# Feed-forward normalisation redistributed between GpSimd and the Vector engine, with the side work of the first three MLP chunks rescheduled on Vector, Scalar and Tensor

A Trainium2 kernel in raw Bass, reviewed for correctness before it was run.

## The reference

~~~python
import numpy as np
import jax
import jax.numpy as jnp
def _softmax(x, axis=-1):
    return jax.nn.softmax(x, axis=axis)
def _gelu(x):
    return jax.nn.gelu(x, approximate=True)
def _silu(x):
    return jax.nn.silu(x)
def _sigmoid(x):
    return jax.nn.sigmoid(x)
def _layernorm(x, axis=-1, eps=1e-05):
    m = jnp.mean(x, axis=axis, keepdims=True)
    v = jnp.var(x, axis=axis, keepdims=True)
    return (x - m) / jnp.sqrt(v + eps)
def _scatter_add(tgt, idx, src, axis=0):
    return tgt.at[idx].add(src)
def _segment_sum(src, seg, n):
    return jax.ops.segment_sum(src, seg, n)
kernel_name = 'mk_macaron_d1_jaxref_r4_05bff1'
def setup_inputs(seed: int=0):
    np.random.seed(seed)
    _w = jnp.asarray
    def _L0_attn_setup():
        import jax, jax.numpy as jnp
        import numpy as np
        B, T, D_MODEL = (2, 256, 256)
        H, DEPTH = (8, 5)
        DH = D_MODEL // H
        key = jax.random.key(seed)
        k_x, k_wp, k_bp, k_wv, k_wo = jax.random.split(key, 5)
        x = jax.random.normal(k_x, (B, T, D_MODEL), dtype=jnp.float32)
        Wp = jax.random.normal(k_wp, (D_MODEL, H * DEPTH), dtype=jnp.float32) * 0.02
        bp = jnp.zeros((H * DEPTH,), dtype=jnp.float32)
        Wv = jax.random.normal(k_wv, (D_MODEL, D_MODEL), dtype=jnp.float32) * 0.02
        Wo = jax.random.normal(k_wo, (D_MODEL, D_MODEL), dtype=jnp.float32) * 0.02
        return {'x': x, 'Wp': Wp, 'bp': bp, 'Wv': Wv, 'Wo': Wo}
    _L0_attn_in = _L0_attn_setup()
    def _L0_ffn_setup():
        import math
        import jax, jax.numpy as jnp
        import numpy as np
        HIDDEN = 256
        INTER = 1024
        EXPERTS = 8
        B, T = (4, 512)
        EPS = 1e-12
        CAP_FACTOR = 1.0
        MIN_CAP = 4
        def layer_norm(x, g, b, eps=EPS):
            m = jnp.mean(x, axis=-1, keepdims=True)
            v = jnp.var(x, axis=-1, keepdims=True)
            return (x - m) * jax.lax.rsqrt(v + eps) * g + b
        def top1_gate(x, wg, capacity):
            logits = x @ wg
            gates = jax.nn.softmax(logits, axis=-1)
            E = wg.shape[-1]
            idx = jnp.argmax(gates, axis=-1)
            mask1 = jax.nn.one_hot(idx, E, dtype=gates.dtype)
            locations = jnp.cumsum(mask1, axis=0) - mask1
            mask1 = mask1 * (locations < capacity).astype(gates.dtype)
            gates1_s = jnp.sum(gates * mask1, axis=-1)
            loc_s = jnp.sum(locations * mask1, axis=-1).astype(jnp.int32)
            loc_oh = jax.nn.one_hot(loc_s, capacity, dtype=gates.dtype)
            combine = gates1_s[:, None, None] * mask1[:, :, None] * loc_oh[:, None, :]
            dispatch = jax.lax.stop_gradient((combine > 0).astype(x.dtype))
            return (combine, dispatch)
        key = jax.random.key(seed)
        ks = jax.random.split(key, 8)
        s = 0.02
        return {'x': jax.random.normal(ks[0], (B, T, HIDDEN), jnp.float32), 'attn_nw': jnp.ones((HIDDEN,), jnp.float32), 'attn_nb': jnp.zeros((HIDDEN,), jnp.float32), 'wg': jax.random.normal(ks[1], (HIDDEN, EXPERTS), jnp.float32) * s, 'inter_w': jax.random.normal(ks[2], (EXPERTS, HIDDEN, INTER), jnp.float32) * s, 'inter_b': jnp.zeros((EXPERTS, INTER), jnp.float32), 'output_w': jax.random.normal(ks[3], (EXPERTS, INTER, HIDDEN), jnp.float32) * s, 'output_b': jnp.zeros((EXPERTS, HIDDEN), jnp.float32), 'res_inter_w': jax.random.normal(ks[4], (HIDDEN, INTER), jnp.float32) * s, 'res_inter_b': jnp.zeros((INTER,), jnp.float32), 'res_output_w': jax.random.normal(ks[5], (INTER, HIDDEN), jnp.float32) * s, 'res_output_b': jnp.zeros((HIDDEN,), jnp.float32), 'res_coef': jax.random.normal(ks[6], (HIDDEN, 2), jnp.float32) * s}
    _L0_ffn_in = _L0_ffn_setup()
    _d = {'L0_attn_x': _L0_attn_in['x'], 'L0_attn_Wp': _L0_attn_in['Wp'], 'L0_attn_bp': _L0_attn_in['bp'], 'L0_attn_Wv': _L0_attn_in['Wv'], 'L0_attn_Wo': _L0_attn_in['Wo'], 'L0_ffn_attn_nw': _L0_ffn_in['attn_nw'], 'L0_ffn_attn_nb': _L0_ffn_in['attn_nb'], 'L0_ffn_wg': _L0_ffn_in['wg'], 'L0_ffn_inter_w': _L0_ffn_in['inter_w'], 'L0_ffn_inter_b': _L0_ffn_in['inter_b'], 'L0_ffn_output_w': _L0_ffn_in['output_w'], 'L0_ffn_output_b': _L0_ffn_in['output_b'], 'L0_ffn_res_inter_w': _L0_ffn_in['res_inter_w'], 'L0_ffn_res_inter_b': _L0_ffn_in['res_inter_b'], 'L0_ffn_res_output_w': _L0_ffn_in['res_output_w'], 'L0_ffn_res_output_b': _L0_ffn_in['res_output_b'], 'L0_ffn_res_coef': _L0_ffn_in['res_coef']}
    _x0 = _d['L0_attn_x']
    _d['L0_attn_x'] = jax.random.normal(jax.random.fold_in(jax.random.key(seed), 1), (2, 2048, 256), dtype=_x0.dtype)
    del _x0
    return _d
def reference(L0_attn_x, L0_attn_Wp, L0_attn_bp, L0_attn_Wv, L0_attn_Wo, L0_ffn_attn_nw, L0_ffn_attn_nb, L0_ffn_wg, L0_ffn_inter_w, L0_ffn_inter_b, L0_ffn_output_w, L0_ffn_output_b, L0_ffn_res_inter_w, L0_ffn_res_inter_b, L0_ffn_res_output_w, L0_ffn_res_output_b, L0_ffn_res_coef):
    def _L0_attn_ref(x, Wp, bp, Wv, Wo):
        import jax, jax.numpy as jnp
        import numpy as np
        B, T, D_MODEL = (2, 256, 256)
        H, DEPTH = (8, 5)
        DH = D_MODEL // H
        Bx, Tx, d = x.shape
        paths = jax.nn.sigmoid(x @ Wp + bp)
        paths = paths.reshape(Bx, Tx, H, DEPTH).transpose(0, 2, 1, 3)
        pq = paths[:, :, :, None, :]
        pk = paths[:, :, None, :, :]
        agree = pq * pk + (1.0 - pq) * (1.0 - pk)
        sim = jnp.cumprod(agree, axis=-1).sum(axis=-1) / DEPTH
        mask = jnp.triu(jnp.ones((Tx, Tx), dtype=bool), k=1)
        sim = jnp.where(mask[None, None], -jnp.inf, sim)
        attn = jax.nn.softmax(sim, axis=-1)
        V = (x @ Wv).reshape(Bx, Tx, H, DH).transpose(0, 2, 1, 3)
        ctx = jnp.einsum('bhqk,bhkd->bhqd', attn, V)
        ctx = ctx.transpose(0, 2, 1, 3).reshape(Bx, Tx, d)
        return ctx @ Wo
    def _L0_ffn_ref(x, attn_nw, attn_nb, wg, inter_w, inter_b, output_w, output_b, res_inter_w, res_inter_b, res_output_w, res_output_b, res_coef):
        import math
        import jax, jax.numpy as jnp
        import numpy as np
        HIDDEN = 256
        INTER = 1024
        EXPERTS = 8
        B, T = (4, 512)
        EPS = 1e-12
        CAP_FACTOR = 1.0
        MIN_CAP = 4
        def layer_norm(x, g, b, eps=EPS):
            m = jnp.mean(x, axis=-1, keepdims=True)
            v = jnp.var(x, axis=-1, keepdims=True)
            return (x - m) * jax.lax.rsqrt(v + eps) * g + b
        def top1_gate(x, wg, capacity):
            logits = x @ wg
            gates = jax.nn.softmax(logits, axis=-1)
            E = wg.shape[-1]
            idx = jnp.argmax(gates, axis=-1)
            mask1 = jax.nn.one_hot(idx, E, dtype=gates.dtype)
            locations = jnp.cumsum(mask1, axis=0) - mask1
            mask1 = mask1 * (locations < capacity).astype(gates.dtype)
            gates1_s = jnp.sum(gates * mask1, axis=-1)
            loc_s = jnp.sum(locations * mask1, axis=-1).astype(jnp.int32)
            loc_oh = jax.nn.one_hot(loc_s, capacity, dtype=gates.dtype)
            combine = gates1_s[:, None, None] * mask1[:, :, None] * loc_oh[:, None, :]
            dispatch = jax.lax.stop_gradient((combine > 0).astype(x.dtype))
            return (combine, dispatch)
        Bx, Tx, M = x.shape
        S = Bx * Tx
        E = wg.shape[-1]
        capacity = max(MIN_CAP, math.ceil(S / E * CAP_FACTOR))
        residual = x.reshape(S, M)
        attn_out = layer_norm(residual, attn_nw, attn_nb)
        combine, dispatch = top1_gate(attn_out, wg, capacity)
        dispatched = jnp.einsum('sec,sm->ecm', dispatch, attn_out)
        h = jax.nn.gelu(jnp.einsum('ecm,emi->eci', dispatched, inter_w) + inter_b[:, None, :], approximate=True)
        expert_out = jnp.einsum('eci,eim->ecm', h, output_w) + output_b[:, None, :]
        moe_out = jnp.einsum('sec,ecm->sm', combine, expert_out)
        rh = jax.nn.gelu(attn_out @ res_inter_w + res_inter_b, approximate=True)
        res_mlp_out = rh @ res_output_w + res_output_b
        coef = jax.nn.softmax(attn_out @ res_coef, axis=-1)
        out = res_mlp_out * coef[:, :1] + moe_out * coef[:, 1:]
        out = out + residual
        return out.reshape(Bx, Tx, M)
    x = L0_attn_x
    x = x + 0.5 * _L0_ffn_ref(_layernorm(x, axis=-1), L0_ffn_attn_nw, L0_ffn_attn_nb, L0_ffn_wg, L0_ffn_inter_w, L0_ffn_inter_b, L0_ffn_output_w, L0_ffn_output_b, L0_ffn_res_inter_w, L0_ffn_res_inter_b, L0_ffn_res_output_w, L0_ffn_res_output_b, L0_ffn_res_coef)
    x = x + _L0_attn_ref(_layernorm(x, axis=-1), L0_attn_Wp, L0_attn_bp, L0_attn_Wv, L0_attn_Wo)
    x = x + 0.5 * _L0_ffn_ref(_layernorm(x, axis=-1), L0_ffn_attn_nw, L0_ffn_attn_nb, L0_ffn_wg, L0_ffn_inter_w, L0_ffn_inter_b, L0_ffn_output_w, L0_ffn_output_b, L0_ffn_res_inter_w, L0_ffn_res_inter_b, L0_ffn_res_output_w, L0_ffn_res_output_b, L0_ffn_res_coef)
    return x
_drawn_inputs = setup_inputs
def setup_inputs(seed=0):
    import zlib
    import numpy as np
    out = dict(_drawn_inputs(seed))
    spreads = {'L0_attn_bp': (0.0, 0.8),
     'L0_ffn_attn_nw': (1.0, 0.6),
     'L0_ffn_attn_nb': (0.0, 0.8),
     'L0_ffn_inter_b': (0.0, 0.8),
     'L0_ffn_output_b': (0.0, 0.8),
     'L0_ffn_res_inter_b': (0.0, 0.769),
     'L0_ffn_res_output_b': (0.0, 0.283)}
    factors = {'L0_attn_Wp': 8.0,
     'L0_attn_Wv': 8.0,
     'L0_attn_Wo': 8.0,
     'L0_ffn_wg': 6.76,
     'L0_ffn_inter_w': 8.0,
     'L0_ffn_output_w': 8.0,
     'L0_ffn_res_coef': 5.495}
    for name, (base, spread) in spreads.items():
        noise = np.random.default_rng([zlib.crc32(name.encode()), seed]).standard_normal(out[name].shape)
        drawn = base * np.exp(spread * noise) if base else spread * noise
        out[name] = jnp.asarray(drawn.astype(out[name].dtype))
    for name, factor in factors.items():
        out[name] = (out[name] * factor).astype(out[name].dtype)
    return out
~~~

## The kernel before

This version passed the check below.

Parts that the change does not touch are left out, as marked.

~~~python
from contextlib import ExitStack
from collections import namedtuple
from math import sqrt
import concourse.bass as bass
from concourse import mybir
F32, F32R, F16, I32, U32 = (mybir.dt.float32, mybir.dt.float32r, mybir.dt.float16, mybir.dt.int32,
                            mybir.dt.uint32)
ALU = mybir.AluOpType
ACT = mybir.ActivationFunctionType
AX = mybir.AxisListType.X
P = 128
D = 256
KD = D // P
BATCH, SEQ = 2, 2048
TOKENS = BATCH * SEQ
NT = TOKENS // P
TT = 4
CH = TT * P
NC = TOKENS // CH
INTER = 1024
NK = INTER // P
NE = 8
CAP = TOKENS // NE
assert CAP == CH
NG = NE + 2
LN_EPS, FFN_EPS = 1e-5, 1e-12
H, DEPTH, DH = 8, 5, 32
NF = 2 ** DEPTH
ROW = D + 2
HG = 4
QC = SEQ // CH
MASKED = -30000.0
UP_BANKS = 2
H_RING, HS_RING = 2, 4
AHEAD = 2
EARLY = -1
LATE = (2, 1)
LAST = NC + NE - 1
# ... lines 39 to 43 left out
def macaron(nc, x, Wp, bp, Wv, Wo, nw, nb, wg, inter_w, inter_b, output_w, output_b,
            res_inter_w, res_inter_b, res_output_w, res_output_b, res_coef, out):
    x_tiles = x.rearrange("b (t p) d -> p (b t) d", p=P)
    slots_in = nc.dram_tensor("slots_in", [2 * TOKENS, ROW], F32).ap()
    moe_rows = nc.dram_tensor("moe_rows", [TOKENS + CAP, D], F32).ap()
    with ExitStack() as top:
        def sb(name, shape, dt=F32):
            return top.enter_context(nc.sbuf_tensor(name, shape, dt))
# ... lines 52 to 67 left out
        x_in = [top.enter_context(nc.semaphore(f"x_in{i}")) for i in range(3)]
        w1_in = top.enter_context(nc.semaphore("w1_in"))
# ... lines 70 to 111 left out
def load_x(nc, mem, sp, x_tiles, x_in, c):
    rows = slice(c * TT, (c + 1) * TT)
    sp.dma_start(mem["x_all"][:, rows, :], x_tiles[:, rows, :]).then_inc(x_in[min(c, 2)], 16)
def constants(nc, mem, wg, res_coef, nw, nb, inter_b, res_inter_b, res_inter_w, x_tiles, x_in, w1_in):
    id32, id16, mask16, before16 = mem["id32"], mem["id16"], mem["mask16"], mem["before16"]
    NV = NE * NK + NK + 2 * KD
    with ExitStack() as ctx:
        rows = ctx.enter_context(nc.sbuf_tensor("vec_rows", [NV, P], F32))
        ids = ctx.enter_context(nc.sbuf_tensor("token_ids", [P, NT], I32))
        ranks = ctx.enter_context(nc.sbuf_tensor("rank_ids", [P, NE], I32))
        vec_ps = ctx.enter_context(nc.psum_tensor("vec_ps", [P, NV], F32))
        loaded = ctx.enter_context(nc.semaphore("c_loaded"))
        filled = ctx.enter_context(nc.semaphore("c_filled"))
        made = ctx.enter_context(nc.semaphore("c_made"))
        turned = ctx.enter_context(nc.semaphore("c_turned"))
        block = ctx.enter_context(nc.Block())
        @block.sync
        def _(sp):
            n0 = NE * NK
            load_x(nc, mem, sp, x_tiles, x_in, 0)
            sp.dma_start(rows[0:n0, :], inter_b.rearrange("e (k p) -> (e k) p", p=P)).then_inc(loaded, 16)
            sp.dma_start(rows[n0:n0 + NK, :], res_inter_b.rearrange("(k p) -> k p", p=P)).then_inc(loaded, 16)
            sp.dma_start(rows[n0 + NK:n0 + NK + KD, :], nw.rearrange("(k p) -> k p", p=P)).then_inc(loaded, 16)
            sp.dma_start(rows[n0 + NK + KD:NV, :], nb.rearrange("(k p) -> k p", p=P)).then_inc(loaded, 16)
            with nc.allow_non_contiguous_dma("router weights, once"):
                sp.dma_start(mem["wgc"][:, :, 0:NE], wg.rearrange("(k p) e -> p k e", p=P)).then_inc(loaded, 16)
# ... lines 138 to 166 left out
        def _(pe):
            pe.wait_ge(filled, 6)
            pe.wait_ge(loaded, 96)
            nc.tensor.transpose(vec_ps[:], rows[:], id32[0:NV, 0:NV]).then_inc(turned, 1)
        @block.vector
        def _(dve):
            dve.wait_ge(turned, 1)
            nc.vector.tensor_copy(mem["vecT"][:], vec_ps[:]).then_inc(made, 1)
class Mlp:
    def __init__(self, nc, ctx, sems, tag):
        def sb(name, shape, dt=F32):
            return ctx.enter_context(nc.sbuf_tensor(f"{tag}_{name}", shape, dt))
        def sem(name):
            return sems.enter_context(nc.semaphore(f"{tag}_{name}"))
# ... lines 181 to 184 left out
        self.up_ps = [ctx.enter_context(nc.psum_tensor(f"{tag}_up{i}", [P, CH], F32)) for i in range(UP_BANKS)]
        self.down_ps = [ctx.enter_context(nc.psum_tensor(f"{tag}_down{i}", [P, CH], F32)) for i in range(TT)]
        self.side = [ctx.enter_context(nc.psum_tensor(f"{tag}_side{i}", [P, CH], F32)) for i in range(2)]
# ... lines 188 to 198 left out
    def split_x_lo(self, dve, c, source):
        dve.wait_ge(self.x_hid, c + 1)
        self.nc.vector.tensor_tensor(self.x_lo[:], source, self.x_hi[:], ALU.subtract).then_inc(self.x_split, 1)
    def up(self, pe, c, k, w1_hi, w1_lo, first):
        nc = self.nc
# ... lines 204 to 223 left out
    def split_h(self, dve, c, k, first):
# ... lines 225 to 228 left out
        h, hi, lo = self.h[:, k % H_RING, :], self.h_hi[:, k % HS_RING, :], self.h_lo[:, k % HS_RING, :]
        nc.vector.tensor_tensor(lo, h, hi, ALU.subtract).then_inc(self.h_split, 1)
    def down(self, pe, c, k, w2_hi, w2_lo, first):
        nc = self.nc
# ... lines 233 to 256 left out
def split_sems(ctx, nc, tag, names):
    return {n: ctx.enter_context(nc.semaphore(f"{tag}_{n}")) for n in names.split()}
# ... lines 259 to 261 left out
W_RING, W_AHEAD = 8, 4
class ExpertFeed:
    WEIGHT_CHUNKS = NC // 2
    ROW_CHUNKS = NC // 2 + -(-TT * ROW // (KD * CH))
# ... lines 266 to 277 left out
    def load_half(self, sp, e, half, sem, value):
        HALF = NK // 2
# ... lines 280 to 282 left out
    def load_rows(self, sp, e, waits):
        for sem, value in waits:
            sp.wait_ge(sem, value)
        sp.dma_start(self.rows, self.in_rows[e]).then_inc(self.rows_in, 16)
def ffn_programs(nc, ctx, sems, mem, layer, x_tiles, x_in, res_w1, res_w2, res_b2, inter_w, output_w, output_b, slots_in,
                 moe_rows, out, w1_in):
    last_layer = layer == 1
    NORMED = layer
# ... lines 291 to 294 left out
    def sb(name, shape, dt=F32):
        return ctx.enter_context(nc.sbuf_tensor(f"{tag}_{name}", shape, dt))
# ... lines 297 to 307 left out
    with nc.sbuf_tensor(f"{tag}_y_all", [P, NT, ROW], F32) as y_all:
# ... lines 309 to 336 left out
    eb2_in = [sems.enter_context(nc.semaphore(f"{tag}_eb2_in{i}")) for i in range(2)]
    e_in = [sems.enter_context(nc.semaphore(f"{tag}_e_in{i}")) for i in range(2)]
# ... lines 339 to 342 left out
    w_in = [w1_in] + [sems.enter_context(nc.semaphore(f"{tag}_w_in{i}")) for i in range(1, 3)]
    NB = NE * NK + NK
# ... lines 345 to 347 left out
    def sync(sp):
# ... lines 349 to 356 left out
        for rows, width, done in ((slots_in, ROW, "zeroed"),) + (((moe_rows, D, "moe_zeroed"),) if layer == 0 else ()):
            for i in range(TOKENS // CH):
                sp.dma_start(rows[i * CH:(i + 1) * CH, :].rearrange("(p a) d -> p a d", a=TT),
                             zeros[:, 0:width].unsqueeze(1).to_broadcast([P, TT, width])).then_inc(s[done], 16)
        def store_x(c, at, after=None):
            if last_layer:
                sp.wait_ge(s["updated"], c + 1 if after is None else after)
                sp.dma_start(out[at:at + CH, :].rearrange("(t p) d -> p t d", p=P),
                             x_all[:, c * TT:(c + 1) * TT, :]).then_inc(s["x_out"], 16)
        def load_eb2(e, half):
            sp.dma_start(eb2[:, half, :], output_b[e].rearrange("(a n) -> a n", a=1).to_broadcast([P, D])).then_inc(eb2_in[half], 16)
        HALF = NK // 2
# ... lines 369 to 386 left out
                e = i * 2 + half
                feed.load_rows(sp, e, [(s["e_turned"], e), (s["token_read"], e)])
                feed.load_half(sp, e, 0, s["e_split"], (e - 1) * NK + HALF)
                sp.wait_ge(m.evacuated, first_late + (e - 1))
                load_eb2(e, half)
                feed.load_half(sp, e, 1, s["e_split"], (e - 1) * NK + 2 * HALF)
        if last_layer:
            rows = out[(NC - 1) * CH:NC * CH, :].rearrange("(t p) d -> p t d", p=P)
            sp.wait_ge(s["stored"], 16 * TT * NE)
            sp.dma_start(y[:], rows).then_inc(s["last_in"], 16)
            for half in range(2):
                at = slice(half * TT // 2, (half + 1) * TT // 2)
                sp.wait_ge(s["updated"], NC - 1 + half + 1)
                sp.dma_start(rows[:, at, :], y[:, at, :]).then_inc(s["last_out"], 16)
            sp.wait_ge(s["last_out"], 32)
    def gpsimd(pool):
        nc.gpsimd.memset(zeros[:], 0.0).then_inc(s["zeros_ready"], 1)
        nc.gpsimd.tensor_scalar(y_all[:, :, D], mem["spare"][:], 1.0 - TOKENS, None, ALU.add)
        def norm(a):
            mean, r = mv[:, a % 2, :, 0], rstd[:, a % 2]
            rows = slice(a * TT, (a + 1) * TT)
            if a < NORMED:
                nc.gpsimd.tensor_copy(y_all[:, rows, 0:D], y[:])
            else:
                pool.wait_ge(s["var_ready"], a + 1 - NORMED)
                nc.gpsimd.tensor_tensor(r.rearrange("p a t -> p (a t)"), var[:, a % 2].rearrange("p a t -> p (a t)"),
                                        mem["minus_half"][:], ALU.pow).then_inc(s["rstd_ready"], 1)
                pool.wait_ge(s["rstd_ready"], a + 1 - NORMED)
                for t in range(TT):
                    i = nc.gpsimd.tensor_scalar(y_all[:, a * TT + t, 0:D], x_all[:, a * TT + t, :], mean[:, t:t + 1],
                                                r[:, 1, t:t + 1], ALU.subtract, ALU.mult)
                i.then_inc(s["y_ready"], 1)
            nc.gpsimd.tensor_scalar(lin[:, 0, :], r[:, 0, :], 0.5, 1.0, ALU.mult, ALU.add)
            nc.gpsimd.tensor_tensor(lin[:, 1, :], mean, r[:, 0, :], ALU.mult).then_inc(s["lin_ready"], 1)
            pool.wait_ge(s["lin_ready"], a * 2 + 1)
            nc.gpsimd.tensor_scalar(lin[:, 1, :], lin[:, 1, :], -0.5, None, ALU.mult).then_inc(s["lin_ready"], 1)
            pool.wait_ge(s["lin_ready"], a * 2 + 2)
            for t in range(TT):
                i = nc.gpsimd.tensor_scalar(x_all[:, a * TT + t, :], x_all[:, a * TT + t, :], lin[:, 0, t:t + 1],
                                            lin[:, 1, t:t + 1], ALU.mult, ALU.add)
            i.then_inc(s["x_made"], 1)
        for a in range(NC):
            norm(a)
        pool.wait_ge(s["x_made"], NC)
        pool.wait_ge(s["scatter_ready"], 1)
        pool.wait_ge(s["zeroed"], 16 * (TOKENS // CH))
        for t in range(NT):
            nc.gpsimd.indirect_dma_start(
                out=slots_in, out_offset=bass.IndirectOffsetOnAxis(ap=scatter_at[:, t:t + 1], axis=0),
                in_=y_all[:, t, :], in_offset=None).then_inc(s["scattered"], 16)
        pool.wait_ge(s["scattered"], 16 * NT)
        def give_back(e, first=False):
            if not first:
                pool.wait_ge(s["idled"], e)
            pool.wait_ge(s["to_ready"], e + 1)
            pool.wait_ge(s["done_ready"], e + 1)
            nc.gpsimd.tensor_tensor(pool_idle[:], mem["minus_half"][:, 0:1], mem["minus_half"][:, 0:1],
                                    ALU.mult).then_inc(s["idled"], 1)
            for t in range(TT):
                nc.gpsimd.indirect_dma_start(
                    out=to_rows, out_offset=bass.IndirectOffsetOnAxis(ap=to[:, t:t + 1], axis=0),
                    in_=part[:, t, :], in_offset=None, **how).then_inc(s["stored"], 16)
# ... lines 449 to 457 left out
    def vector(dve, beside=None):
        v = nc.vector
        def stats_of(a):
            if not NORMED and a in (1, 2):
                dve.wait_ge(x_in[a], 16 if a == 1 else 16 * (NC - 2))
            if a >= 2:
                dve.wait_ge(s["x_made"], a - 1)
            n = (a - NORMED) * 2
            for t in range(TT):
                i = v.bn_stats(stats[:, t, :], x_all[:, a * TT + t, :])
            i.then_inc(s["stat_chain"], 1)
            wait_carried(nc, dve, idle[:], s["stat_chain"], n + 1)
            for t in range(TT):
                i = v.bn_aggr(mv[:, a % 2, t, :], stats[:, t, :])
            i.then_inc(s["stat_chain"], 1)
            dve.wait_ge(s["stat_chain"], n + 2)
            v.tensor_scalar(var[:, a % 2, 0, :], mv[:, a % 2, :, 1], LN_EPS, None, ALU.add)
            v.tensor_scalar(var[:, a % 2, 1, :], mv[:, a % 2, :, 1], 1.0 + FFN_EPS, FFN_EPS * LN_EPS, ALU.mult,
                            ALU.add).then_inc(s["var_ready"], 1)
        def logits_of(a):
            dve.wait_ge(s["logits_done"], a + 1)
            v.tensor_copy(logits[:, bass.ds(a * TT, TT), :],
                          m.side[0][:, 0:TT * NG].rearrange("p (t g) -> p t g", g=NG)).then_inc(s["logits_read"], 1)
            dve.wait_ge(s["logits_read"], a + 1)
            v.tensor_tensor(dif[:], logits[:, bass.ds(a * TT, TT), NE], logits[:, bass.ds(a * TT, TT), NE + 1],
                            ALU.subtract).then_inc(s["dif_ready"], 1)
        def mix_of(a):
            dve.wait_ge(s["th_ready"], a + 1)
            v.tensor_scalar(c0[:, bass.ds(a * TT, TT)], th[:], 0.25, 0.25, ALU.mult, ALU.add)
            v.tensor_scalar(c1[:, bass.ds(a * TT, TT)], th[:], -0.25, 0.25, ALU.mult, ALU.add)
        def empty(c, turn):
            if turn > c:
                dve.wait_ge(s["stored"], 16 * TT * NE)
            if turn == 0:
                dve.wait_ge(s["b2_in"], 16)
            dve.wait_ge(m.down_done, turn * NK + NK)
            for t in range(TT):
                i = v.tensor_tensor(part[:, t, :], m.down_ps[t][:, 0:D], b2[:], ALU.add)
            i.then_inc(m.evacuated, 1)
            dve.wait_ge(m.evacuated, turn + 1)
            dve.wait_ge(s["x_made"], c + 1)
            for t in range(TT):
                i = v.scalar_tensor_tensor(x_all[:, c * TT + t, :], part[:, t, :], c0[:, c * TT + t:c * TT + t + 1],
                                           x_all[:, c * TT + t, :], ALU.mult, ALU.add)
            i.then_inc(s["updated"], 1)
        def empty_last():
# ... lines 504 to 508 left out
            for n in range(2):
# ... lines 510 to 513 left out
                for t in range(n * half, (n + 1) * half):
                    x = y[:, t, :] if last_layer else x_all[:, c * TT + t, :]
                    i = v.scalar_tensor_tensor(x, part[:, t, :], c0[:, c * TT + t:c * TT + t + 1], x, ALU.mult, ALU.add)
                i.then_inc(s["updated"], 1)
        def rows_T(c):
            return aT_all[:, NC - 1 - c]
        def mlp(c, beside=None, turn=None):
            turn = c if turn is None else turn
            for k in range(NK):
                if k == NK - 1:
                    dve.wait_ge(s["aT_all_ready"], c + 2)
                    m.split_x_hi(dve, turn + 1, rows_T(c + 1))
                m.split_h(dve, turn, k, turn == 0)
                if k == NK - 1:
                    m.split_x_lo(dve, turn + 1, rows_T(c + 1))
                for f in (beside or {}).get(k, ()):
                    f()
            empty(c, turn)
        def mlp_before_experts(c, beside, after):
            for k in range(NK):
                m.split_h(dve, c, k, False)
                for f in beside.get(k, ()):
                    f()
            dve.wait_ge(s["e_aT_ready"], 1)
            m.split_x_hi(dve, c + 1, aT[:])
            m.split_x_lo(dve, c + 1, aT[:])
            for f in after:
                f()
            empty(c, c)
        def mlp_last(beside):
            for k in range(NK):
                m.split_h(dve, LAST, k, False)
                for f in beside.get(k, ()):
                    f()
            empty_last()
        def norms(c):
            a, b, d = c * 3 + 1, c * 3 + 2, c * 3 + 3
            at = {0: [lambda: logits_of(d - 3), lambda: stats_of(a)], 2: [lambda: mix_of(d - 3)],
                  5: [lambda: logits_of(a)], 6: [lambda: mix_of(a)]}
            if c:
                at[0].insert(0, lambda: mix_of(b - 3))
            if b < NC:
                at[3] = [lambda: stats_of(b)]
                at[7] = [lambda: logits_of(b)]
                at[5].append(lambda: stats_of(d))
            return at
        if not NORMED:
            dve.wait_ge(x_in[0], 16)
            stats_of(0)
        for i, (parts, raw) in enumerate(pieces):
            dve.wait_ge(s["w_hid"], i + 1)
            v.tensor_tensor(parts[1], raw, parts[0], ALU.subtract).then_inc(s["w_split"], 1)
            if i == 0:
                dve.wait_ge(s["aT_all_ready"], 1)
                m.split_x_hi(dve, 0, rows_T(0))
                m.split_x_lo(dve, 0, rows_T(0))
        mlp(0, norms(0))
        chain = [0]
        def link(i):
            chain[0] += 1
            i.then_inc(s["gate"], 1)
            dve.wait_ge(s["gate"], chain[0])
        rank = mem["rank"][:].unsqueeze(1).to_broadcast([P, NT, NE])
        gates = logits[:, :, 0:NE]
        def bc_e(ap):
            return ap.unsqueeze(2).to_broadcast([P, ap.shape[1], NE])
        def choose():
            link(v.tensor_reduce(top[:], gates, AX, ALU.max))
            v.tensor_tensor(lm[:], gates, bc_e(top[:]), ALU.subtract).then_inc(s["lm_ready"], 1)
            link(v.tensor_tensor(eq[:], gates, bc_e(top[:]), ALU.is_equal))
            link(v.tensor_tensor(eq[:], eq[:], rank, ALU.mult))
            link(v.tensor_reduce(best[:], eq[:], AX, ALU.max))
            link(v.tensor_tensor(hot[:], rank, bc_e(best[:]), ALU.is_equal))
            v.tensor_copy(hot16[:], hot[:]).then_inc(s["hot_ready"], 1)
            link(v.tensor_scalar(base[:], best[:], float(-CAP), float(NE * CAP), ALU.mult, ALU.add))
        def place():
            dve.wait_ge(s["counted"], 1)
# ... lines 591 to 593 left out
            link(v.tensor_tensor_scan(incl[:].rearrange(flat), mem["same_expert"][:].rearrange(flat),
                                      m.side[1][:, NE * NT:2 * NE * NT], 0.0, ALU.mult, ALU.add))
            link(v.tensor_tensor(locs[:], incl[:], total, ALU.subtract))
            i = v.tensor_tensor(locs[:], locs[:], before, ALU.add)
            i.then_inc(s["placed"], 1)
# ... lines 599 to 609 left out
        def weigh():
            dve.wait_ge(s["ex_ready"], 1)
            link(v.tensor_reduce(t0[:], ex[:], AX, ALU.add))
            link(v.reciprocal(rec[:], t0[:]))
            v.tensor_tensor(y_all[:, :, D + 1], rec[:], c1[:], ALU.mult).then_inc(s["scatter_ready"], 1)
        def also(at, more):
            return {k: at.get(k, []) + more.get(k, []) for k in set(at) | set(more)}
        mlp(1, norms(1))
# ... lines 618 to 621 left out
        def split_w(e, k):
            HALF = NK // 2
# ... lines 624 to 632 left out
            v.tensor_tensor(ew1[1][:, r, :, :], a1, ew1[0][:, r, :, :], ALU.subtract)
            v.tensor_tensor(ew2[1][:, r, :], a2, ew2[0][:, r, :], ALU.subtract).then_inc(s["e_split"], 1)
        def tokens_of(e):
            dve.wait_ge(feed.rows_in, (e + 1) * 16)
# ... lines 637 to 640 left out
            v.scalar_tensor_tensor(vacant[:], mem["spare"][:, 0:TT], 1.0, vacant[:], ALU.add,
                                   ALU.mult).then_inc(s["token_chain"], 1)
            dve.wait_ge(s["token_chain"], e * 2 + 2)
            v.scalar_tensor_tensor(token[:], marks, -1.0, vacant[:], ALU.add, ALU.add).then_inc(s["token_read"], 1)
        def expert(e, parity, first=False, last=False):
# ... lines 646 to 674 left out
            for t in range(TT):
                i = v.tensor_scalar(part[:, t, :], part[:, t, :], weight_now[:, t:t + 1], None, ALU.mult)
            i.then_inc(s["done_ready"], 1)
        def first_weights(k):
            if k == 0:
                dve.wait_ge(s["scattered"], 16 * NT)
            split_w(0, k)
        mlp_before_experts(first_late - 1, {6: [lambda: first_weights(0)], 7: [lambda: first_weights(1)]},
                           [lambda: first_weights(2), lambda: tokens_of(0), lambda: first_weights(3)])
        expert(0, 0, first=True)
        with dve.Fori(0, NE // 2 - 1) as i:
# ... lines 686 to 690 left out
        mlp_last((beside or {}).get(NC - 1, {}))
    def scalar(act, beside=None):
        def aT_of(a):
            act.wait_ge(s["turned"], a + 1)
            for kd in range(KD):
                i = nc.scalar.activation(aT_all[:, NC - 1 - a, kd, :], m.side[kd][:], ACT.Identity,
                                         bias=shift[kd], scale=gain[kd])
            i.then_inc(s["aT_all_ready"], 1)
        def th_of(a):
            act.wait_ge(s["dif_ready"], a + 1)
            nc.scalar.activation(th[:], dif[:], ACT.Tanh, scale=0.5).then_inc(s["th_ready"], 1)
        def mlp(turn, beside=None):
            for k in range(NK):
                m.gelu(act, turn, k, b1[k], turn == 0)
                for f in (beside or {}).get(k, ()):
                    f()
        def norms(c):
            a, b, d = c * 3 + 1, c * 3 + 2, c * 3 + 3
            at = {2: [lambda: th_of(d - 3)], 4: [lambda: aT_of(a)], 6: [lambda: th_of(a)]}
            if c:
                at[0] = [lambda: th_of(b - 3)]
            if b < NC:
                at[6].append(lambda: aT_of(b))
                at[7] = [lambda: aT_of(d)]
            return at
        def ex_of():
            act.wait_ge(s["lm_ready"], 1)
            nc.scalar.activation(ex[:], lm[:], ACT.Exp).then_inc(s["ex_ready"], 1)
        for i, (parts, raw) in enumerate(pieces):
            act.wait_ge(w_in[i], 16)
            nc.scalar.copy(parts[0], raw).then_inc(s["w_hid"], 1)
            if i == 0:
                aT_of(0)
        mlp(0, norms(0))
        mlp(1, norms(1))
        mlp(2, norms(2))
        mlp(3, {0: [ex_of]})
        for c in range(4, first_late - 1):
            mlp(c)
        def slots_T(e, first=False):
            act.wait_ge(s["e_turned"], e + 1)
            if not first:
                act.wait_ge(m.x_split, e + first_late)
            for kd in range(KD):
                i = nc.scalar.activation(aT[:, kd, :], m.side[kd][:], ACT.Identity, bias=shift[kd], scale=gain[kd])
            i.then_inc(s["e_aT_ready"], 1)
        def expert(e, last=False):
            for k in range(NK):
                m.gelu(act, e + first_late, k, vecT[:, bass.ds(e * NK + k, 1)], False)
                if k == 4 and not last:
                    slots_T(e + 1)
        mlp(first_late - 1, {7: [lambda: slots_T(0, True)]})
        with act.Fori(0, NE - 1) as e:
            expert(e)
# ... lines 745 to 747 left out
    def tensor(pe, beside=None):
        def turn(a):
            if a >= NORMED:
                pe.wait_ge(s["y_ready"], a + 1 - NORMED)
            if a:
                pe.wait_ge(s["aT_all_ready"], a)
                pe.wait_ge(s["dif_ready"], a)
            for kd in range(KD):
                for t in range(TT):
                    rows = y[:, t, :] if a < NORMED else y_all[:, a * TT + t, :]
                    i = nc.tensor.transpose(m.side[kd][:, t * P:(t + 1) * P], rows[:, kd * P:(kd + 1) * P], mem["id32"][:])
            i.then_inc(s["turned"], 1)
        def route(a):
            pe.wait_ge(s["aT_all_ready"], a + 1)
            for t in range(TT):
                for kd in range(KD):
                    i = nc.tensor.matmul(m.side[0][:, t * NG:(t + 1) * NG], aT_all[:, NC - 1 - a, kd, t * P:(t + 1) * P],
                                         wgc[:, kd, :], start=(kd == 0), stop=(kd == KD - 1))
            i.then_inc(s["logits_done"], 1)
        def count():
            pe.wait_ge(s["hot_ready"], 1)
            hot_et = hot16[:].rearrange("p t e -> p e t")
            for k, sums in enumerate((mem["before16"], mem["ones16"])):
                i = nc.tensor.matmul(m.side[1][:, k * NE * NT:(k + 1) * NE * NT].rearrange("p (e t) -> p e t", e=NE),
                                     sums[:], hot_et, start=True, stop=True)
            i.then_inc(s["counted"], 1)
        def weights(pe, k, is_up, first=False):
            if first and k in ((0, NK // 2) if is_up else (0,)):
                pe.wait_ge(s["w_split"], (1 if k == 0 else 3) if is_up else 2)
            n = slice(k * P, (k + 1) * P)
            return (lambda kd: w1[0][:, kd, n]), (lambda kd: w1[1][:, kd, n]), w2[0][:, k, :], w2[1][:, k, :]
        def norms(c):
            a, b, d = c * 3 + 1, c * 3 + 2, c * 3 + 3
            at = {EARLY: lambda: route(d - 3), 2: lambda: turn(a), 3: lambda: route(a)}
            if b < NC:
                at.update({4: lambda: turn(b), 5: lambda: route(b), 7: lambda: turn(d)})
            return at
        turn(0)
        m.tensor_chunk(pe, 0, lambda pe, k, is_up: weights(pe, k, is_up, True), True, norms(0))
        m.tensor_chunk(pe, 1, weights, False, norms(1))
        m.tensor_chunk(pe, 2, weights, False, {**norms(2), 7: count})
        for c in range(3, first_late - 1):
            m.tensor_chunk(pe, c, weights)
        def turn_slots(e, first=False):
            pe.wait_ge(feed.rows_in, (e + 1) * 16)
            if not first:
                pe.wait_ge(s["e_aT_ready"], e)
            for kd in range(KD):
                for t in range(TT):
                    i = nc.tensor.transpose(m.side[kd][:, t * P:(t + 1) * P], feed.rows[:, t, kd * P:(kd + 1) * P],
                                            mem["id32"][:])
            i.then_inc(s["e_turned"], 1)
        def expert(e, last=False):
            def expert_weights(pe, k, is_up):
                r = k % W_RING
                if is_up:
                    pe.wait_ge(s["e_split"], e * NK + (k + 1))
                return (lambda kd: ew1[0][:, r, kd, :]), (lambda kd: ew1[1][:, r, kd, :]), ew2[0][:, r, :], ew2[1][:, r, :]
            m.tensor_chunk(pe, e + first_late, expert_weights, False, None if last else {EARLY: lambda: turn_slots(e + 1)})
        m.tensor_chunk(pe, first_late - 1, weights, False, {6: lambda: turn_slots(0, True)})
        with pe.Fori(0, NE - 1) as e:
            expert(e)
        expert(NE - 1, last=True)
        for c in range(first_late, NC):
            m.tensor_chunk(pe, c + NE, weights, False, (beside or {}).get(c))
    return Programs(sync, gpsimd, vector, scalar, tensor, s, m)
NPROJ = D + H * DEPTH
V_RING = SEQ // P + 2 * TT
PRODUCTS = ((0, 0), (0, 1), (1, 0))
NG2, NP2 = H // HG, HG // 2
STEPS = [(c, g, j) for c in range(QC) for g in range(NG2) for j in range(TT * (c + 1))]
NSTEP = len(STEPS)
P_RING = 5
TURNS = TT * 16
# ... lines 822 to 827 left out
BESIDE = [
# ... lines 829 to 843 left out
PIECES = [
# ... lines 845 to 875 left out
def attention_programs(nc, ctx, sems, mem, ffn, Wp, bp, Wv, Wo, moe_rows):
    x_all = mem["x_all"]
    def sb(name, shape, dt=F32):
        return ctx.enter_context(nc.sbuf_tensor(f"a_{name}", shape, dt))
    def ps(name, shape):
        return ctx.enter_context(nc.psum_tensor(f"a_{name}", shape, F32))
# ... lines 882 to 888 left out
    KT = [early_keys[:, 0], early_keys[:, 1], late_keys[:, 0], late_keys[:, 1]]
    QT = sb("QT", [P, 2, H, CH], F16)
    V = sb("V", [P, V_RING, D])
# ... lines 892 to 903 left out
    S = [ps(f"S{i}", [P, 2, CH]) for i in range(NP2)]
# ... lines 905 to 911 left out
    moe_in = [sems.enter_context(nc.semaphore(f"a_moe_in{i}")) for i in range(3)]
    s_done = [sems.enter_context(nc.semaphore(f"a_s_done{i}")) for i in range(NP2)]
    exp_done = [sems.enter_context(nc.semaphore(f"a_exp_done{i}")) for i in range(NP2)]
    steps = [(b, c, g, j) for b in range(BATCH) for c, g, j in STEPS]
    NS = len(steps)
# ... lines 917 to 950 left out
    def sync(sp):
# ... lines 952 to 991 left out
        for n in range(5, NC):
            turn_features(n)
    def gpsimd(pool):
        nc.gpsimd.memset(coef[:, 0:1], sqrt(subset_coefficient(0)))
        for m in range(1, DEPTH + 1):
            i = nc.gpsimd.memset(coef[:, 2 ** (m - 1):2 ** m], sqrt(subset_coefficient(m)))
        nc.gpsimd.memset(mono[:, :, 0:1], 1.0).then_inc(s["mono_one"], 1)
        def power(n):
            pool.wait_ge(s["var_ready"], n + 1)
            nc.gpsimd.tensor_tensor(rstd, var, mem["minus_half"][:, 0:TT], ALU.pow).then_inc(s["rstd_ready"], 1)
        def next_power():
            pool.wait_ge(s["var_ready"], NC + 1)
            nc.gpsimd.tensor_tensor(rstd2.rearrange("p a t -> p (a t)"), var2.rearrange("p a t -> p (a t)"),
                                    mem["minus_half"][:], ALU.pow).then_inc(s["rstd_ready"], 1)
        def one_again(n):
            if n + 1 < NC:
                pool.wait_ge(s["mono_used"], n + 1)
                nc.gpsimd.memset(mono[:, :, 0:1], 1.0).then_inc(s["mono_one"], 1)
        power(0)
        power(1)
# ... lines 1012 to 1022 left out
    def tensor(pe):
        def turn(n, kd, bank):
            pe.wait_ge(s["y_ready"], n + 1)
            for t in range(TT):
                i = nc.tensor.transpose(bank[:, t * P:(t + 1) * P], y[:, t, kd * P:(kd + 1) * P], mem["id32"][:])
# ... lines 1028 to 1153 left out
    def scalar(act):
# ... lines 1155 to 1169 left out
        def early_yT(n):
            for kd in range(KD):
                yT_of(n, kd, early_banks[kd])
        def th_of(n):
            act.wait_ge(s["z_read"], (n + 1) * TT)
            nc.scalar.activation(th[:], z[:], ACT.Tanh, scale=0.5).then_inc(s["th_ready"], 1)
# ... lines 1176 to 1196 left out
        def rest():
# ... lines 1198 to 1201 left out
            for q in range(NS):
                for hp in range(NP2):
                    exps(q, hp)
                G = group_of(q)
# ... lines 1206 to 1218 left out
    def vector(dve):
        v = nc.vector
        CHAIN, FCHAIN = 2, DEPTH + 2
        def stats_of(rows, k):
            for t in range(TT):
                i = v.bn_stats(stats[:, t, :], x_all[:, rows * TT + t, :])
# ... lines 1225 to 1230 left out
        def next_stats():
# ... lines 1232 to 1234 left out
            v.tensor_scalar(var2[:, 1, :], mv[:, :, 1], 1.0 + FFN_EPS, FFN_EPS * LN_EPS, ALU.mult,
                            ALU.add).then_inc(s["var_ready"], 1)
        def next_norm():
            dve.wait_ge(s["rstd_ready"], NC + 1)
            dve.wait_ge(s["turned"], NC * KD)
            for t in range(TT):
                v.tensor_scalar(y[:, t, :], x_all[:, t, :], mv[:, t, 0:1], rstd2[:, 1, t:t + 1],
                                ALU.subtract, ALU.mult)
        def combine(n):
# ... lines 1244 to 1246 left out
            add = early_moe.get(n, moe[:])
            v.tensor_tensor(rows, rows, add, ALU.add).then_inc(s["combined"], 1)
        def stats_(n):
            dve.wait_ge(s["combined"], n + 1)
            stats_of(n, n)
            v.tensor_scalar(var, mv[:, :, 1], LN_EPS, None, ALU.add).then_inc(s["var_ready"], 1)
        def norm(n):
            dve.wait_ge(s["rstd_ready"], n + 1)
            if n:
                dve.wait_ge(s["turned"], n * KD)
            for t in range(TT):
                i = v.tensor_scalar(y[:, t, :], x_all[:, n * TT + t, :], mv[:, t, 0:1], rstd[:, t:t + 1],
                                    ALU.subtract, ALU.mult)
            i.then_inc(s["y_ready"], 1)
        def split_wo():
            dve.wait_ge(s["w_in"], 64)
            v.tensor_copy(wo[0][:], raw_o).then_inc(s["wo_hid"], 1)
            dve.wait_ge(s["wo_hid"], 1)
            v.tensor_tensor(wo[1][:], raw_o, wo[0][:], ALU.subtract).then_inc(s["wo_split"], 1)
        def early_read(n):
            if n == 0:
# ... lines 1268 to 1306 left out
        def keep(n, g):
            G = n * NG2 + g
# ... lines 1309 to 1315 left out
        def divide(n, g, half=None):
            G = n * NG2 + g
# ... lines 1318 to 1322 left out
            else:
                dve.wait_ge(s["pv_done"], last_of[G] + 1)
                source = cx[G % 2]
            v.tensor_tensor(dd[:, g, q], source[:, q], dd[:, g, q], ALU.mult).then_inc(s["divided"], 1)
            dve.wait_ge(s["divided"], done + 1)
            if n:
# ... lines 1329 to 1331 left out
            v.tensor_tensor(ctx_parts[1][:, g, q], dd[:, g, q], ctx_parts[0][:, g, q],
                            ALU.subtract).then_inc(s["ctx_ready"], 1)
        def add(n, half, bank=None):
            if bank is None:
                bank = misc
            dve.wait_ge(s["wo_done"], n * 2 + half + 1)
            rows = x_all[:, n * TT + 2 * half:n * TT + 2 * half + 2, :]
            v.tensor_tensor(rows, rows, bank[:, 0:CH].rearrange("p (t d) -> p t d", d=D), ALU.add).then_inc(s["added"], 1)
        def sums(q):
            for hp in range(NP2):
# ... lines 1342 to 1375 left out
_INS = ["L0_attn_x", "L0_attn_Wp", "L0_attn_bp", "L0_attn_Wv", "L0_attn_Wo", "L0_ffn_attn_nw", "L0_ffn_attn_nb",
        "L0_ffn_wg", "L0_ffn_inter_w", "L0_ffn_inter_b", "L0_ffn_output_w", "L0_ffn_output_b",
        "L0_ffn_res_inter_w", "L0_ffn_res_inter_b", "L0_ffn_res_output_w", "L0_ffn_res_output_b", "L0_ffn_res_coef"]
def kernel(**inputs):
# ... lines 1380 to 1385 left out
    for name in _INS:
        a = _np.ascontiguousarray(inputs[name])
        arrays[f"in_{name}"] = a
        args.append(nc.dram_tensor(f"in_{name}", a.shape, _mybir.dt.from_np(a.dtype), kind="ExternalInput").ap())
    args.append(nc.dram_tensor("out_0", (TOKENS + CAP, D), _mybir.dt.from_np(_np.dtype("float32")),
# ... lines 1391 to 1395 left out
~~~

## The change

The scaled rows `y_all` that feed the transposes and the scatter are now produced on the Vector engine by `y_of`. GpSimd keeps the power (`power`) and the in-place rewrite of `x_all` (`x_of`), and it runs the power of chunk a+1 ahead of the rewrite of chunk a, so the normalisation leaves the slow engine's critical path. To fit the new producer, logits, mixing, transposes and routing move to later k slots. Each third chunk's transpose and `aT_of` slip into the start of the next MLP chunk.

~~~diff
--- before.py
+++ after.py
@@ -401,33 +401,33 @@
             sp.wait_ge(s["last_out"], 32)
     def gpsimd(pool):
         nc.gpsimd.memset(zeros[:], 0.0).then_inc(s["zeros_ready"], 1)
         nc.gpsimd.tensor_scalar(y_all[:, :, D], mem["spare"][:], 1.0 - TOKENS, None, ALU.add)
-        def norm(a):
-            mean, r = mv[:, a % 2, :, 0], rstd[:, a % 2]
-            rows = slice(a * TT, (a + 1) * TT)
+        def power(a):
+            pool.wait_ge(s["var_ready"], a + 1 - NORMED)
+            nc.gpsimd.tensor_tensor(rstd[:, a % 2].rearrange("p a t -> p (a t)"), var[:, a % 2].rearrange("p a t -> p (a t)"),
+                                    mem["minus_half"][:], ALU.pow).then_inc(s["rstd_ready"], 1)
+        def x_of(a):
+            mean, r = mv[:, a % 2, :, 0], rstd[:, a % 2, 0, :]
             if a < NORMED:
-                nc.gpsimd.tensor_copy(y_all[:, rows, 0:D], y[:])
+                nc.gpsimd.tensor_copy(y_all[:, a * TT:(a + 1) * TT, 0:D], y[:])
             else:
-                pool.wait_ge(s["var_ready"], a + 1 - NORMED)
-                nc.gpsimd.tensor_tensor(r.rearrange("p a t -> p (a t)"), var[:, a % 2].rearrange("p a t -> p (a t)"),
-                                        mem["minus_half"][:], ALU.pow).then_inc(s["rstd_ready"], 1)
-                pool.wait_ge(s["rstd_ready"], a + 1 - NORMED)
-                for t in range(TT):
-                    i = nc.gpsimd.tensor_scalar(y_all[:, a * TT + t, 0:D], x_all[:, a * TT + t, :], mean[:, t:t + 1],
-                                                r[:, 1, t:t + 1], ALU.subtract, ALU.mult)
-                i.then_inc(s["y_ready"], 1)
-            nc.gpsimd.tensor_scalar(lin[:, 0, :], r[:, 0, :], 0.5, 1.0, ALU.mult, ALU.add)
-            nc.gpsimd.tensor_tensor(lin[:, 1, :], mean, r[:, 0, :], ALU.mult).then_inc(s["lin_ready"], 1)
+                pool.wait_ge(s["y_ready"], a + 1 - NORMED)
+            nc.gpsimd.tensor_scalar(lin[:, 0, :], r, 0.5, 1.0, ALU.mult, ALU.add)
+            nc.gpsimd.tensor_tensor(lin[:, 1, :], mean, r, ALU.mult).then_inc(s["lin_ready"], 1)
             pool.wait_ge(s["lin_ready"], a * 2 + 1)
             nc.gpsimd.tensor_scalar(lin[:, 1, :], lin[:, 1, :], -0.5, None, ALU.mult).then_inc(s["lin_ready"], 1)
             pool.wait_ge(s["lin_ready"], a * 2 + 2)
             for t in range(TT):
                 i = nc.gpsimd.tensor_scalar(x_all[:, a * TT + t, :], x_all[:, a * TT + t, :], lin[:, 0, t:t + 1],
                                             lin[:, 1, t:t + 1], ALU.mult, ALU.add)
             i.then_inc(s["x_made"], 1)
-        for a in range(NC):
-            norm(a)
+        if not NORMED:
+            power(0)
+        for a in range(1, NC):
+            power(a)
+            x_of(a - 1)
+        x_of(NC - 1)
         pool.wait_ge(s["x_made"], NC)
         pool.wait_ge(s["scatter_ready"], 1)
         pool.wait_ge(s["zeroed"], 16 * (TOKENS // CH))
         for t in range(NT):
@@ -473,8 +473,14 @@
             dve.wait_ge(s["stat_chain"], n + 2)
             v.tensor_scalar(var[:, a % 2, 0, :], mv[:, a % 2, :, 1], LN_EPS, None, ALU.add)
             v.tensor_scalar(var[:, a % 2, 1, :], mv[:, a % 2, :, 1], 1.0 + FFN_EPS, FFN_EPS * LN_EPS, ALU.mult,
                             ALU.add).then_inc(s["var_ready"], 1)
+        def y_of(a):
+            dve.wait_ge(s["rstd_ready"], a + 1 - NORMED)
+            for t in range(TT):
+                i = v.tensor_scalar(y_all[:, a * TT + t, 0:D], x_all[:, a * TT + t, :], mv[:, a % 2, t, 0:1],
+                                    rstd[:, a % 2, 1, t:t + 1], ALU.subtract, ALU.mult)
+            i.then_inc(s["y_ready"], 1)
         def logits_of(a):
             dve.wait_ge(s["logits_done"], a + 1)
             v.tensor_copy(logits[:, bass.ds(a * TT, TT), :],
                           m.side[0][:, 0:TT * NG].rearrange("p (t g) -> p t g", g=NG)).then_inc(s["logits_read"], 1)
@@ -547,20 +553,22 @@
                     f()
             empty_last()
         def norms(c):
             a, b, d = c * 3 + 1, c * 3 + 2, c * 3 + 3
-            at = {0: [lambda: logits_of(d - 3), lambda: stats_of(a)], 2: [lambda: mix_of(d - 3)],
-                  5: [lambda: logits_of(a)], 6: [lambda: mix_of(a)]}
+            at = {0: [lambda: stats_of(a)], 2: [lambda: logits_of(d - 3), lambda: y_of(a)],
+                  3: [], 4: [lambda: mix_of(d - 3)], 5: [lambda: logits_of(a)], 6: [lambda: mix_of(a)]}
             if c:
                 at[0].insert(0, lambda: mix_of(b - 3))
             if b < NC:
-                at[3] = [lambda: stats_of(b)]
-                at[7] = [lambda: logits_of(b)]
+                at[3].append(lambda: stats_of(b))
+                at[4].append(lambda: y_of(b))
                 at[5].append(lambda: stats_of(d))
+                at[7] = [lambda: logits_of(b), lambda: y_of(d)]
             return at
         if not NORMED:
             dve.wait_ge(x_in[0], 16)
             stats_of(0)
+            y_of(0)
         for i, (parts, raw) in enumerate(pieces):
             dve.wait_ge(s["w_hid"], i + 1)
             v.tensor_tensor(parts[1], raw, parts[0], ALU.subtract).then_inc(s["w_split"], 1)
             if i == 0:
@@ -705,14 +713,14 @@
                 for f in (beside or {}).get(k, ()):
                     f()
         def norms(c):
             a, b, d = c * 3 + 1, c * 3 + 2, c * 3 + 3
-            at = {2: [lambda: th_of(d - 3)], 4: [lambda: aT_of(a)], 6: [lambda: th_of(a)]}
+            at = {3: [lambda: th_of(d - 3)], 4: [lambda: aT_of(a)], 6: [lambda: th_of(a)]}
             if c:
                 at[0] = [lambda: th_of(b - 3)]
+                at[1] = [lambda: aT_of(d - 3)]
             if b < NC:
                 at[6].append(lambda: aT_of(b))
-                at[7] = [lambda: aT_of(d)]
             return at
         def ex_of():
             act.wait_ge(s["lm_ready"], 1)
             nc.scalar.activation(ex[:], lm[:], ACT.Exp).then_inc(s["ex_ready"], 1)
@@ -777,11 +785,13 @@
             n = slice(k * P, (k + 1) * P)
             return (lambda kd: w1[0][:, kd, n]), (lambda kd: w1[1][:, kd, n]), w2[0][:, k, :], w2[1][:, k, :]
         def norms(c):
             a, b, d = c * 3 + 1, c * 3 + 2, c * 3 + 3
-            at = {EARLY: lambda: route(d - 3), 2: lambda: turn(a), 3: lambda: route(a)}
+            at = {0: lambda: route(d - 3), 2: lambda: turn(a), 3: lambda: route(a)}
+            if c:
+                at[EARLY] = lambda: turn(d - 3)
             if b < NC:
-                at.update({4: lambda: turn(b), 5: lambda: route(b), 7: lambda: turn(d)})
+                at.update({4: lambda: turn(b), 5: lambda: route(b)})
             return at
         turn(0)
         m.tensor_chunk(pe, 0, lambda pe, k, is_up: weights(pe, k, is_up, True), True, norms(0))
         m.tensor_chunk(pe, 1, weights, False, norms(1))
~~~

## The check

The check is the build for the chip, then a run in the instruction-level simulator with its race detector on. The run must end, and the outputs must be finite and agree with the reference within bounds. The ways it can end:

A. it passes
B. a data race: two accesses to the same memory (SBUF, PSUM or DRAM) that nothing orders, a PSUM bank conflict among them
C. a semaphore race: a wait that different increments can meet, or an increment or clear that is not ordered with a wait and can change what the wait sees
D. deadlock or hang: instructions wait on each other for ever, whether the build finds the cycle, the simulator stops, or the run times out
E. NaN or inf turns up in an output or on the way
F. wrong values: finite, but they differ from the reference by more than the check allows
G. a read of memory that was never written or still holds another tile's data, or an access out of bounds
H. the build refuses the kernel: no space, an operand or instruction that the hardware rules do not allow, or a check of the builder such as low-precision accumulation
I. the chip stops the program with an error

## The review, before the run

Constants used: NC = 8, TT = 4, and NORMED is 0 in layer 0 and 1 in layer 1. Chunks 0 to 2 carry the side work.

**`rstd`, `var`, `mv` (two slots each).** GpSimd runs [power(0)], power(1), x_of(0), power(2), x_of(1), …, power(7), x_of(6), x_of(7).
- The old `pool.wait_ge(s["rstd_ready"], …)` is gone. `x_of(a)` now waits on `y_ready`, which `y_of(a)` raises only after its own wait on `rstd_ready` for the same a. The read of `r` is therefore still ordered.
- Slot reuse holds. `stats_of(a+2)` waits for `x_made >= a+1`, so `x_of(a)`, and `y_of(a)` before it, have finished with `mv` and `rstd`. `power(a+2)` waits for that `stats_of` through `var_ready`.
- In layer 1, `x_of(0)` takes the copy branch and reads slot 0 before `power(2)` rewrites it.

**`x_all`.** `y_of(a)` reads it and `x_of(a)` overwrites it after `y_ready`. `empty(c)` still waits for `x_made >= c + 1`. Safe.

**`y_all`.** GpSimd writes column D, `y_of` writes 0:D, and `weigh` writes D+1. The scatter waits for `x_made` = 8 and `scatter_ready`, which cover all three. In layer 1, `y` reaches chunk 0 of `y_all` through `x_of(0)`. No column is left unwritten.

**Counts.** `rstd_ready` and `y_ready` reach 8 in layer 0 and 7 in layer 1, and every wait uses a+1−NORMED. `lin_ready` stays at 2 per chunk. Each has one incrementing engine.

**`th` and `dif`.** Vector order is logits(0), mix(0), logits(1), mix(1), …, logits(7), mix(7). So `th_of(a)`, gated by `dif_ready`, cannot overwrite `th` before mix(a−1) has read it.

**`side` banks.** Tensor order remains turn(a), route(a) for a = 0 to 7, then `count`. `turn` waits for `aT_all_ready` and `dif_ready`, and `route` waits for `aT_all_ready >= a+1`. No bank is written while it is being read.

**Cycles, chunk 0.**
- turn(1) at k=2 waits for Vector k=2, which needs gelu(2).
- th_of(0) at Scalar k=3 needs Vector k=2.
- aT_of(1) at Scalar k=4 needs turn(1), and route(1) needs that. This requires up(4) before slot 3, as in the passing version.
- turn(2) at k=4 needs Vector k=5 for `dif_ready`, as before.
- y_of(3) at Vector k=7 needs power(3). That follows x_of(1), which needs only y_of(1), and stats_of(3) at k=5.

**Cycles, chunk 1.**
- `EARLY` turn(3) needs y_of(3) and logits(2), both in Vector chunk 0.
- route(3) at slot 0 needs aT_of(3) after gelu(1,1), so it needs up(1) issued by slot 0. `AHEAD = 2` and the existing one-step-ahead dependencies fit that, though `tensor_chunk` is elided.
- logits(3) at Vector k=2 follows.

Chunk 2 repeats this with 5, 6 and 7, and `count` at 7 collides with no key. The `mlp` wait for `aT_all_ready >= c + 2` is met early.

**Operands and numerics.** `y_of` uses two fp32 [P,1] scalars and the same subtract-then-multiply in fp32. `at[3] = []` and the later appends are well formed.

**Least trusted: `lin`.** It is a single buffer. For a ≤ 5, the next write in x_of(a+1) follows power(a+2), whose `var_ready` implies `x_made >= a+1`. Between x_of(6) and x_of(7) there is no power. `pool.wait_ge(s["y_ready"], …)` does not imply x_of(6) has finished, because y_of(7) depends only on power(7), issued earlier.

The write of `lin[:, 0, :]` in x_of(7) thus follows the scalar reads of x_of(6) by GpSimd program order alone. It is a write after read on one engine. The Trainium skill's GPSIMD Engine Reference says each core finishes its own share before starting the next instruction, and both accesses use the same partitions. The earlier writes of `lin` were already waited on by `lin_ready`, so no unguarded read-after-write or write-after-write remains. The residual risk is a detector that demands a semaphore even here.

Chances: A 0.69, B 0.16, C 0.02, D 0.07, E 0.01, F 0.02, G 0.01, H 0.01, I 0.01.

Forecast: A

## The result

The version failed with a data race.

~~~text
RaceCondition: Single-core race (core 0)
WRITE(f0_lin) without proper synchronization with prior op READ(f0_lin) which is Pool instruction #78, but this WRITE is only synchronized with Pool instructions through #77.
Prior Instruction I-481 :  PL TensorScalarPtr wait:S[f0_lin_ready]>=14 out=[dt.float32@x_all_set+6144:[[8192, 128], [1, 256]]] in=[dt.float32@x_all_set+6144:[[8192, 128], [1, 256]], dt.float32@f0_lin_set:[[8, 128], [1, 1]], dt.float32@f0_lin_set+4:[[8, 128], [1, 1]]] op0=AluOpType.mult reverse0=False op1=AluOpType.add reverse1=False apply_transpose=False is_tensor_scalar_addr=False is_scalar_tensor_tensor=False is_tensor_tensor_scan=False negate_second_output=False 
Current Instruction I-486 :  PL TensorScalarPtr wait:S[f0_y_ready]>=8 out=[dt.float32@f0_lin_set:[[8, 128], [1, 4]]] in=[dt.float32@rstd_set+8:[[16, 128], [1, 4]], 0.5, 1] op0=AluOpType.mult reverse0=False op1=AluOpType.add reverse1=False apply_transpose=False is_tensor_scalar_addr=False is_scalar_tensor_tensor=False is_tensor_tensor_scan=False negate_second_output=False 
~~~

## The repair

A later version passed the same check. Against the failing version:

~~~diff
--- before.py
+++ after.py
@@ -406,18 +406,20 @@
             pool.wait_ge(s["var_ready"], a + 1 - NORMED)
             nc.gpsimd.tensor_tensor(rstd[:, a % 2].rearrange("p a t -> p (a t)"), var[:, a % 2].rearrange("p a t -> p (a t)"),
                                     mem["minus_half"][:], ALU.pow).then_inc(s["rstd_ready"], 1)
         def x_of(a):
             mean, r = mv[:, a % 2, :, 0], rstd[:, a % 2, 0, :]
             if a < NORMED:
                 nc.gpsimd.tensor_copy(y_all[:, a * TT:(a + 1) * TT, 0:D], y[:])
             else:
                 pool.wait_ge(s["y_ready"], a + 1 - NORMED)
+            if a:
+                pool.wait_ge(s["x_made"], a)
             nc.gpsimd.tensor_scalar(lin[:, 0, :], r, 0.5, 1.0, ALU.mult, ALU.add)
             nc.gpsimd.tensor_tensor(lin[:, 1, :], mean, r, ALU.mult).then_inc(s["lin_ready"], 1)
             pool.wait_ge(s["lin_ready"], a * 2 + 1)
             nc.gpsimd.tensor_scalar(lin[:, 1, :], lin[:, 1, :], -0.5, None, ALU.mult).then_inc(s["lin_ready"], 1)
             pool.wait_ge(s["lin_ready"], a * 2 + 2)
             for t in range(TT):
                 i = nc.gpsimd.tensor_scalar(x_all[:, a * TT + t, :], x_all[:, a * TT + t, :], lin[:, 0, t:t + 1],
                                             lin[:, 1, t:t + 1], ALU.mult, ALU.add)
             i.then_inc(s["x_made"], 1)
~~~

## Why

The fault is a write after read on `lin` inside GpSimd, at the last `x_of` call, which stands after the loop, in layer 0. `lin` is a single buffer. Each `x_of(a)` writes it and then reads it as per-partition scalars in four `tensor_scalar` instructions over `x_all`.

The message fixes both sides:

- The read has output `x_all_set+6144`. A row of `x_all` is 256 elements, so this is row 24 = 6·4 + 0, that is `x_of(6)` with t = 0. Its wait of 14 is `a * 2 + 2` for a = 6.
- The write waits for `f0_y_ready` of 8 and reads `rstd_set+8`. That is slot 1, so it is the first instruction of `x_of(7)`.

GpSimd's last wait on its own progress was `lin_ready >= 14`. The -0.5 `tensor_scalar` just ahead of the t = 0 read satisfied it. This matches "only synchronized with Pool instructions through #77", with the read as #78. The reads for t = 1 to 3 come later still, so they are uncovered too.

`pool.wait_ge(s["y_ready"], a + 1 - NORMED)` adds nothing here. `y_of(7)` waits for `rstd_ready` of 8, which `power(7)` raises, and `power(7)` stands before `x_of(6)` on GpSimd. Vector, for its part, had waited only for `x_made >= 6`, in `stats_of(7)`. Neither fact covers `x_of(6)`.

Only the last trip is exposed. For a from 1 to 6, `power(a + 1)` runs before `x_of(a)` and waits for `var_ready`. `stats_of(a + 1)` raised that after its own wait for `x_made >= a`, so `x_of(a - 1)` is known to be finished. No `power` stands between `x_of(6)` and `x_of(7)`, so that indirect order ends there.

The passing version had the order by another route. In `norm(a)` the `pow` came after all of `norm(a - 1)`, and `pool.wait_ge(s["rstd_ready"], a + 1 - NORMED)` waited for it before `lin` was written. That wait therefore covered the previous trip's reads of `lin` as well as `r`. The change dropped the wait and also moved the `pow` ahead of the previous trip. Putting the same wait back in `x_of` would not help at a = 7, because it would cover GpSimd only through `power(7)` (not run).

The effective repair is two lines: `if a:` and `pool.wait_ge(s["x_made"], a)`. At a = 7 the wait is for 7, which the t = 3 instruction of `x_of(6)` raises. GpSimd is then synchronised past every earlier read of `lin`. This is a real order between reads and write, not a way of hiding them from the check. On trips 1 to 6 the count has already been reached by the path above, so there the wait is redundant. No other line differs, so `y_of`, the earlier `power` and the new slots on Vector, Scalar and Tensor all stayed as they were and passed.

By the same reading, layer 1 has the same gap between its last two `x_of` calls. The failing run stopped in layer 0 and did not show it.

## On a chip

Probably only the checker objects: the Trainium skill's GPSIMD Engine Reference says each core serves its own 16 partitions and starts the next instruction when its share of the current one is done, and here both the reads and the write of `lin` stay on the same partitions. That page warns of reading what a different core wrote and does not expressly promise this write-after-read order, and no chip run is shown.

## The review in hindsight

The review found the exact pair and chose another letter. It named `lin` as least trusted, saw that "Between x_of(6) and x_of(7) there is no power", and saw that `y_ready` does not imply `x_of(6)` is finished. Its trip arithmetic for the earlier chunks was right as well.

The step that went wrong was to let the pair rest on "GpSimd program order alone". That treats a same-engine write after read as needing no wait. The closing words "no unguarded read-after-write or write-after-write remains" are true of `lin` but leave out exactly that kind. The argument concerned what the cores do, whereas the check asks for a semaphore order. The review raised that very doubt and gave B only 0.16.

The passing code gave the assumption no support. On the first item the review noted that the old `rstd_ready` wait was gone and tested it only for `r`. It did not ask what else that wait ordered. Because the old `pow` stood after the previous trip's reads of `lin`, the wait also covered this pair. The passing version therefore gave no sign that the check accepts `lin` being rewritten without one.

## What to carry to other kernels

When a change removes a wait or hoists the instruction it waits for, list every buffer that wait ordered, not only the one it seems to be for. A same-engine wait may also be what protects a single scratch buffer from the next trip. Under this race detector, program order on GpSimd did not order this write after the earlier read; look for a completed wait that covers the read. After software pipelining, check the last trip by itself, because the look-ahead stage that ordered the earlier trips is missing there.
